# Per-batch completion semaphores for the staged gate stores, and the tail of the attention block that feeds the recurrence

A Trainium2 kernel in raw Bass, reviewed for correctness before it was run.

## The reference

~~~python
import numpy as np
import jax
import jax.numpy as jnp
def _softmax(x, axis=-1):
    return jax.nn.softmax(x, axis=axis)
def _gelu(x):
    return jax.nn.gelu(x, approximate=True)
def _silu(x):
    return jax.nn.silu(x)
def _sigmoid(x):
    return jax.nn.sigmoid(x)
def _layernorm(x, axis=-1, eps=1e-05):
    m = jnp.mean(x, axis=axis, keepdims=True)
    v = jnp.var(x, axis=axis, keepdims=True)
    return (x - m) / jnp.sqrt(v + eps)
def _scatter_add(tgt, idx, src, axis=0):
    return tgt.at[idx].add(src)
def _segment_sum(src, seg, n):
    return jax.ops.segment_sum(src, seg, n)
kernel_name = 'mk_cond_resid_d4_seqx_r4_20ee24'
def setup_inputs(seed: int=0):
    np.random.seed(seed)
    _w = jnp.asarray
    def _rec_inputs():
        import jax
        import jax.numpy as jnp
        _rk = jax.random.key(seed)
        x = -0.0003929 + 0.9999 * jax.random.normal(jax.random.fold_in(_rk, 1), (4, 512, 512), jnp.float32)
        _lenS = 512 - jax.random.randint(jax.random.fold_in(_rk, 7), (4,), 0, max(1, 512 // 4) + 1, jnp.int32)
        _lenS2 = 512 - jax.random.randint(jax.random.fold_in(_rk, 8), (4,), 0, max(1, 512 // 4) + 1, jnp.int32)
        cond_2048 = 0.00782532 + 1.00527 * jax.random.normal(jax.random.fold_in(_rk, 11), (4, 512), jnp.float32)
        return (x, cond_2048)
    x, cond_2048 = _rec_inputs()
    def _L0_cond_setup():
        import jax, jax.numpy as jnp
        import numpy as np
        HEADS = 16
        EPS = 1e-06
        def _rms_norm(x, g):
            xf = x.astype(jnp.float32)
            y = xf * jax.lax.rsqrt(jnp.mean(xf * xf, axis=-1, keepdims=True) + EPS)
            return y.astype(x.dtype) * g
        key = jax.random.key(seed)
        ks = jax.random.split(key, 6)
        b, n, dim, emb_dim = (4, 512, 512, 512)
        d_head = dim // HEADS
        return {'x': jax.random.normal(ks[0], (b, n, dim), jnp.float32), 'emb': jax.random.normal(ks[1], (b, 1, emb_dim), jnp.float32), 'W_emb': jax.random.normal(ks[2], (emb_dim, 2 * dim), jnp.float32) * emb_dim ** (-0.5), 'b_emb': jnp.zeros((2 * dim,), jnp.float32), 'g_norm': jnp.ones((dim,), jnp.float32), 'W_qkv': jax.random.normal(ks[3], (dim, 3 * dim), jnp.float32) * dim ** (-0.5), 'g_q': jnp.ones((d_head,), jnp.float32), 'g_k': jnp.ones((d_head,), jnp.float32), 'W_out': jax.random.normal(ks[4], (dim, dim), jnp.float32) * dim ** (-0.5)}
    _L0_cond_all = _L0_cond_setup()
    _L0_cond_in = {k: v for k, v in _L0_cond_all.items() if k in ('W_emb', 'b_emb', 'g_norm', 'W_qkv', 'g_q', 'g_k', 'W_out')}
    del _L0_cond_all
    def _L1_cond_setup():
        import jax, jax.numpy as jnp
        import numpy as np
        B, T, D = (16, 128, 512)
        key = jax.random.key(seed)
        k0, k1, k2, k3 = jax.random.split(key, 4)
        scale = 1.0 / np.sqrt(D)
        return {'initial_state': jax.random.normal(k0, (B, D), jnp.float32), 'inputs': jax.random.normal(k1, (B, T, D), jnp.float32), 'W_ih': jax.random.normal(k2, (D, 3 * D), jnp.float32) * scale, 'W_hh': jax.random.normal(k3, (D, 3 * D), jnp.float32) * scale, 'b_ih': jnp.zeros((3 * D,), jnp.float32), 'b_hh': jnp.zeros((3 * D,), jnp.float32)}
    _L1_cond_all = _L1_cond_setup()
    _L1_cond_in = {k: v for k, v in _L1_cond_all.items() if k in ('W_ih', 'W_hh', 'b_ih', 'b_hh')}
    del _L1_cond_all
    def _L2_cond_setup():
        import jax, jax.numpy as jnp
        import numpy as np
        key = jax.random.key(seed)
        k1, k2 = jax.random.split(key)
        B, T, C, K = (4, 1024, 512, 4)
        x = jax.random.normal(k1, (B, T, C), dtype=jnp.float32)
        w = jax.random.normal(k2, (K, 1, C), dtype=jnp.float32) * 0.1
        return {'x': x, 'w': w}
    _L2_cond_all = _L2_cond_setup()
    _L2_cond_in = {k: v for k, v in _L2_cond_all.items() if k in ()}
    del _L2_cond_all
    def _L3_cond_setup():
        import jax, jax.numpy as jnp
        import numpy as np
        key = jax.random.key(seed)
        k1, k2, k3 = jax.random.split(key, 3)
        B, L, D, K = (4, 1024, 512, 4)
        x = jax.random.normal(k1, (B, L, D), dtype=jnp.float32)
        w = jax.random.normal(k2, (K, 1, D), dtype=jnp.float32) * 0.1
        b = jax.random.normal(k3, (D,), dtype=jnp.float32) * 0.1
        return {'x': x, 'w': w, 'b': b}
    _L3_cond_all = _L3_cond_setup()
    _L3_cond_in = {k: v for k, v in _L3_cond_all.items() if k in ('b',)}
    del _L3_cond_all
    return {'x': x, 'cond_2048': cond_2048, 'L0_cond_W_emb': _L0_cond_in['W_emb'], 'L0_cond_b_emb': _L0_cond_in['b_emb'], 'L0_cond_g_norm': _L0_cond_in['g_norm'], 'L0_cond_W_qkv': _L0_cond_in['W_qkv'], 'L0_cond_g_q': _L0_cond_in['g_q'], 'L0_cond_g_k': _L0_cond_in['g_k'], 'L0_cond_W_out': _L0_cond_in['W_out'], 'L1_cond_W_ih': _L1_cond_in['W_ih'], 'L1_cond_W_hh': _L1_cond_in['W_hh'], 'L1_cond_b_ih': _L1_cond_in['b_ih'], 'L1_cond_b_hh': _L1_cond_in['b_hh'], 'L3_cond_b': _L3_cond_in['b']}
def reference(x, cond_2048, L0_cond_W_emb, L0_cond_b_emb, L0_cond_g_norm, L0_cond_W_qkv, L0_cond_g_q, L0_cond_g_k, L0_cond_W_out, L1_cond_W_ih, L1_cond_W_hh, L1_cond_b_ih, L1_cond_b_hh, L3_cond_b):
    import jax
    import jax.numpy as jnp
    def _L0_cond_ref(x, emb, W_emb, b_emb, g_norm, W_qkv, g_q, g_k, W_out):
        import jax, jax.numpy as jnp
        import numpy as np
        HEADS = 16
        EPS = 1e-06
        def _rms_norm(x, g):
            xf = x.astype(jnp.float32)
            y = xf * jax.lax.rsqrt(jnp.mean(xf * xf, axis=-1, keepdims=True) + EPS)
            return y.astype(x.dtype) * g
        b, n, dim = x.shape
        h = HEADS
        d = dim // h
        scale_shift = emb @ W_emb + b_emb
        scale, shift = jnp.split(scale_shift, 2, axis=-1)
        xn = _rms_norm(x, g_norm) * (1.0 + scale) + shift
        qkv = xn @ W_qkv
        qkv = qkv.reshape(b, n, 3, h, d)
        q, k, v = jnp.moveaxis(qkv, 2, 0)
        q = jnp.swapaxes(q, 1, 2)
        k = jnp.swapaxes(k, 1, 2)
        v = jnp.swapaxes(v, 1, 2)
        q = _rms_norm(q, g_q)
        k = _rms_norm(k, g_k)
        logits = jnp.einsum('bhqd,bhkd->bhqk', q, k) * d ** (-0.5)
        attn = jax.nn.softmax(logits, axis=-1)
        o = jnp.einsum('bhqk,bhkd->bhqd', attn, v)
        o = jnp.swapaxes(o, 1, 2).reshape(b, n, dim)
        return o + o @ W_out
    def _L1_cond_ref(initial_state, inputs, W_ih, W_hh, b_ih, b_hh):
        import jax, jax.numpy as jnp
        import numpy as np
        B, T, D = (16, 128, 512)
        def cell(h, x):
            gi = x @ W_ih + b_ih
            gh = h @ W_hh + b_hh
            i_r, i_z, i_n = jnp.split(gi, 3, axis=-1)
            h_r, h_z, h_n = jnp.split(gh, 3, axis=-1)
            r = jax.nn.sigmoid(i_r + h_r)
            z = jax.nn.sigmoid(i_z + h_z)
            n = jnp.tanh(i_n + r * h_n)
            h_new = (1.0 - z) * n + z * h
            return (h_new, h_new)
        xs = jnp.swapaxes(inputs, 0, 1)
        _, hs = jax.lax.scan(cell, initial_state, xs)
        return jnp.swapaxes(hs, 0, 1)
    def _L2_cond_ref(x, w):
        import jax, jax.numpy as jnp
        import numpy as np
        K = w.shape[0]
        C = x.shape[-1]
        y = jax.lax.conv_general_dilated(x, w, window_strides=(1,), padding=[(K - 1, 0)], dimension_numbers=('NHC', 'HIO', 'NHC'), feature_group_count=C)
        return y
    def _L3_cond_ref(x, w, b):
        import jax, jax.numpy as jnp
        import numpy as np
        K = w.shape[0]
        D = x.shape[-1]
        y = jax.lax.conv_general_dilated(x, w, window_strides=(1,), padding=[(K - 1, 0)], feature_group_count=D, dimension_numbers=('NWC', 'WIO', 'NWC'))
        return y + b
    x = x + _L0_cond_ref(x, cond_2048[:, None, :], L0_cond_W_emb, L0_cond_b_emb, L0_cond_g_norm, L0_cond_W_qkv, L0_cond_g_q, L0_cond_g_k, L0_cond_W_out)
    x = x + _L1_cond_ref(cond_2048, x, L1_cond_W_ih, L1_cond_W_hh, L1_cond_b_ih, L1_cond_b_hh)
    x = x + _L2_cond_ref(x, cond_2048[:, None, :])
    x = x + _L3_cond_ref(x, cond_2048[:, None, :], L3_cond_b)
    return x
_drawn_inputs = setup_inputs
def setup_inputs(seed=0):
    import zlib
    import numpy as np
    out = dict(_drawn_inputs(seed))
    spreads = {'L0_cond_b_emb': (0.0, 0.1),
     'L0_cond_g_norm': (1.0, 0.2),
     'L0_cond_g_q': (1.0, 0.6),
     'L0_cond_g_k': (1.0, 0.6),
     'L1_cond_b_ih': (0.0, 0.329),
     'L1_cond_b_hh': (0.0, 0.53)}
    factors = {'L3_cond_b': 8.0}
    for name, (base, spread) in spreads.items():
        noise = np.random.default_rng([zlib.crc32(name.encode()), seed]).standard_normal(out[name].shape)
        drawn = base * np.exp(spread * noise) if base else spread * noise
        out[name] = jnp.asarray(drawn.astype(out[name].dtype))
    for name, factor in factors.items():
        out[name] = (out[name] * factor).astype(out[name].dtype)
    return out
~~~

## The kernel before

This version failed with a semaphore race:

~~~text
SemaphoreRace: DVE (I-1705) waits for semaphore $166 g_store >= 16, which can be met by SP (I-74) (incremented it to 16) and also by SP (I-76) (incremented it to 32): on hardware the wait may pass after either.
~~~

Parts that the change does not touch are left out, as marked.

~~~python
import math
import concourse.bass as bass
from concourse import mybir
from contextlib import ExitStack
F32 = mybir.dt.float32
BF16 = mybir.dt.bfloat16
ALU = mybir.AluOpType
ACT = mybir.ActivationFunctionType
AX = mybir.AxisListType
B, T, D, HEADS = 4, 512, 512, 16
P = 128
C = D // P
NG = 4
DH = D // HEADS
TAPS = B
PAD = TAPS - 1
TP = T + PAD
TB = T // P
NI = C * B
EPS = 1e-6
NS = C * B
R_COND, R_GN, R_B3, R_BES, R_BEH, R_BN, R_GQ, R_GK, NR = 0, 4, 5, 6, 7, 8, 9, 10, 11
def build(nc, x, vec, w_emb, w_qk, w_v, w_out, w_rz, w_n, w_hh, b_rz, out):
    with ExitStack() as ctx:
        def sb(name, shape, dt=F32):
            return ctx.enter_context(nc.sbuf_tensor(name, shape, dt))
        def sem(name):
            return ctx.enter_context(nc.semaphore(name))
        ps = ctx.enter_context(nc.psum_tensor("ps", [P, 8 * 512], F32))
        bank = [ps[:, 512 * i:512 * i + 512] for i in range(8)]
        whh = sb("whh", [P, C, 3 * D])
        seq = sb("seq", [P, NI, TP])
        vecT = sb("vecT", [P, C, NR])
        ident = sb("ident", [P, P])
        arena = sb("arena", [P, 36608])
        def at(first, n):
            return arena[:, first:first + n]
        used = [0]
        def take(n):
            used[0] += n
            return at(used[0] - n, n)
        w_all = take(C * 3 * D)
        wqk = w_all[:, 0:8 * D].rearrange("p (c s k n) -> p c s k n", c=C, s=2, k=C)
        wv = w_all[:, 8 * D:12 * D].rearrange("p (k n) -> p k n", k=C)
        wout = take(C * D).rearrange("p (k n) -> p k n", k=C)
        xnT = take(C * T).rearrange("p (c t) -> p c t", c=C)
        v_nat = take(2 * TB * D).rearrange("p (a t n) -> p a t n", a=2, t=TB)
        qT = take(3 * T).rearrange("p (a t) -> p a t", a=3)
        kT = take(3 * T).rearrange("p (a t) -> p a t", a=3)
        raw = take(2 * T).rearrange("p (s t) -> p s t", s=2)
        sqb = take(2 * T).rearrange("p (s t) -> p s t", s=2)
        rnb = take(2 * T).rearrange("p (s t) -> p s t", s=2)
        rsum = take(T)
        xsq = take(C * T).rearrange("p (c t) -> p c t", c=C)
        rxb = take(T)
        NPT = 3
        pT_first = used[0]
        pT = take(NPT * NG * T).rearrange("p (a g t) -> p a g t", a=NPT, g=NG)
        acc = take(NG * T).rearrange("p (g t) -> p g t", g=NG)
        oT = take(2 * C * T).rearrange("p (a c t) -> p a c t", a=2, c=C)
        assert used[0] <= 36608, used
        wemb = at(pT_first, C * 2 * D).rearrange("p (k q G n) -> p k q G n", k=C, q=2, G=NG)
        ones = sb("ones", [P, P])
        onesb = sb("onesb", [P, P])
        ones_h = sb("ones_h", [P, P], BF16)
        ident_h = sb("ident_h", [P, P], BF16)
        top = sb("top", [P, 2, TB * NG])
        top_h = sb("top_h", [P, TB, P], BF16)
        mT = sb("mT", [P, T], BF16)
        modT = sb("modT", [P, 2, C, B])
        sT = sb("sT", [P, 2, C, 32])
        gqs = sb("gqs", [P, 1])
        eps = sb("eps", [P, 1])
        tap = sb("tap", [P, TAPS, NI, 2])
        b3x = sb("b3x", [P, NI, 2])
        seq_cb = seq[:].rearrange("p (c b) t -> p c b t", c=C)
        s_apart = sem("s_apart")
        s_whh, s_wih, s_brz = sem("s_whh"), sem("s_wih"), sem("s_brz")
        PQ, PK, SS, OB = 4, 5, 6, 7
        l_vec, l_emb, l_v, l_out = sem("l_vec"), sem("l_emb"), sem("l_v"), sem("l_out")
        l_x = [sem(f"l_x{b}") for b in range(B)]
        l_qk = [sem(f"l_qk{c}") for c in range(C)]
        d_const, g_const = sem("d_const"), sem("g_const")
        p_emb, d_turn, d_mod, d_wout = sem("p_emb"), sem("d_turn"), sem("d_mod"), sem("d_wout")
        a_xsq, p_xs, a_rx, d_xn, g_xn = sem("a_xsq"), sem("p_xs"), sem("a_rx"), sem("d_xn"), sem("g_xn")
        p_proj, a_raw, a_sq = [[sem(f"{n}_{s}") for s in "qk"] for n in ("p_proj", "a_raw", "a_sq")]
        p_norm, a_ln, a_rn, d_n = [[sem(f"{n}_{s}") for s in "qk"] for n in ("p_norm", "a_ln", "a_rn", "d_n")]
        p_v, a_v, p_out, d_out = sem("p_v"), sem("a_v"), sem("p_out"), sem("d_out")
        p_s, d_max, d_top, p_top, a_top = sem("p_s"), sem("d_max"), sem("d_top"), sem("p_top"), sem("a_top")
        d_hi = sem("d_hi")
        p_st, a_exp, p_pv, g_acc = sem("p_st"), sem("a_exp"), sem("p_pv"), sem("g_acc")
        p_sum, a_lsum, a_rsum, d_o = sem("p_sum"), sem("a_lsum"), sem("a_rsum"), sem("d_o")
        wrz = at(0, 8 * D).rearrange("p (k n) -> p k n", k=C)
        wn = at(8 * D, 4 * D).rearrange("p (k n) -> p k n", k=C)
        n_early = at(8192, C * 3 * P).rearrange("p (c b t) -> p c b t", c=C, b=3)
        gi_n = at(9728, NI * (T + 1)).rearrange("p (i t) -> p i t", i=NI)
        bias_rz = at(18432, 2 * D)
        bias_hh = at(19456, 2 * D)
        stg = (at(20992, 2 * D), at(22016, 2 * D), at(20992, 2 * D), at(6144, 2 * D))
        SLOT, RING, HALF = 384, 16, 8
        ring = at(19456, RING * SLOT).rearrange("p (s n) -> p s n", s=RING)
        gi_d = nc.dram_tensor("gi_d", (B, T, 2 * NG, P), F32).ap()
        s_wn, g_bias, g_sum, g_clear, s_bhn = sem("s_wn"), sem("g_bias"), sem("g_sum"), sem("g_clear"), sem("s_bhn")
        g_unit, g_take, g_store, g_last, g_n = sem("g_unit"), sem("g_take"), sem("g_store"), sem("g_last"), sem("g_n")
        s_ring = [sem("s_ring0"), sem("s_ring1")]
        UNIT = (("n", 0), ("n", 1), (0, 0), (0, 1), ("n", 2), (1, 0), (1, 1), ("n", 3), (2, 0), (2, 1))
        FINAL = (PQ, PK, 0, 1)
        def broadcast(v):
            return v.rearrange("(a n) -> a n", a=1).broadcast_to([P, v.shape[0]])
        def gate_of(c):
            return gi_n.rearrange("p (h b c) t -> p h c b t", h=2, c=2)[:, c // 2, c % 2]
        def load_ring(e, half, first):
            slots = slice(HALF * half, HALF * half + HALF)
            for g in range(NG):
                e.dma_start(ring[32 * g:32 * g + B, slots, 0:2 * P],
                            gi_d[:, first:first + HALF, 2 * g:2 * g + 2, :].rearrange("b t q n -> b t (q n)")
                            ).then_inc(s_ring[half], 16)
        def has_v(n):
            return n < 0 or (n % 4 >= 2 and n // 4 + 1 < B)
        def has_out(n):
            return n >= 4 and n % 4 < 2
        def v_of(n, i):
            return n // 4 + 1, 2 * (n % 2) + i
        def out_of(n, i):
            return n // 4 - 1, 2 * (n % 2) + i
        def has_x(n):
            return n in (1, 5, 9)
        with nc.Block() as block:
            @block.sync
            def _(e):
                e.dma_start(vecT[:].rearrange("p c r -> p (c r)"), vec).then_inc(l_vec, 16)
                e.dma_start(seq_cb[:, :, 0, PAD:TP], x[:, :, 0, :]).then_inc(l_x[0], 16)
                for c in range(2):
                    e.dma_start(wqk[:, c].rearrange("p s k n -> p (s k n)"), w_qk[:, c, :]).then_inc(l_qk[c], 16)
                e.dma_start(wv.rearrange("p k n -> p (k n)"), w_v).then_inc(l_v, 16)
                for c in range(2, C):
                    e.dma_start(wqk[:, c].rearrange("p s k n -> p (s k n)"), w_qk[:, c, :]).then_inc(l_qk[c], 16)
                e.dma_start(seq_cb[:, :, 1, PAD:TP], x[:, :, 1, :]).then_inc(l_x[1], 16)
                e.dma_start(wout.rearrange("p k n -> p (k n)"), w_out).then_inc(l_out, 16)
                for b in range(2, B):
                    e.dma_start(seq_cb[:, :, b, PAD:TP], x[:, :, b, :]).then_inc(l_x[b], 16)
                e.dma_start(whh[:].rearrange("p k n -> p (k n)"), w_hh).then_inc(s_whh, 16)
                e.wait_ge(p_v, TB * B)
                e.dma_start(w_all[:, 8 * D:12 * D], w_n).then_inc(s_wn, 16)
                for s in range(2):
                    e.wait_ge(p_proj[s], NS)
                e.dma_start(w_all[:, 0:8 * D], w_rz).then_inc(s_wih, 16)
                for s in range(2):
                    e.wait_ge(d_n[s], NS)
                e.dma_start(bias_rz, broadcast(b_rz[0:2 * D])).then_inc(g_bias, 16)
                e.dma_start(bias_hh, broadcast(b_rz[2 * D:4 * D])).then_inc(g_bias, 16)
                for b in range(B):
                    if b + 1 < B:
                        e.wait_ge(g_take, UNIT.index((b, 1)) + 1)
                    else:
                        e.wait_ge(g_clear, 1)
                        for g in range(NG):
                            v = b_rz[4 * D + P * g:4 * D + P * g + P]
                            e.dma_start(ring[32 * g:32 * g + B, :, 2 * P:SLOT],
                                        v.rearrange("(a s n) -> a s n", a=1, s=1).broadcast_to([B, RING, P])).then_inc(s_bhn, 16)
                        e.wait_ge(g_take, len(UNIT) + 2)
                    e.dma_start(gi_d[b, 0:P].rearrange("t j n -> t (j n)"), stg[b]).then_inc(g_store, 16)
                e.wait_ge(g_store, 16 * B)
                for half in range(2):
                    load_ring(e, half, HALF * half)
                e.wait_ge(s_bhn, NG * 16)
                e.wait_ge(s_whh, 16)
            @block.gpsimd
            def _(e):
                def wait(sem_, n):
                    e.wait_ge(sem_, n)
                    e.sem_inc(s_apart, 1)
                def add_shift(b):
                    for c in range(C):
                        wait(d_xn, C * b + c + 1)
                        e.tensor_scalar(xnT[:, c], xnT[:, c], modT[:, 1, c, b:b + 1], 0.0, ALU.add, ALU.add
                                        ).then_inc(g_xn, 1)
                def add_first(n):
                    wait(a_exp, 8 * n + 4)
                    if n:
                        wait(p_sum, n)
                    e.tensor_tensor(acc, pT[:, (4 * n) % NPT], pT[:, (4 * n + 1) % NPT], ALU.add).then_inc(g_acc, 1)
                def add_third(n):
                    wait(g_acc, 2 * n + 1)
                    wait(a_exp, 8 * n + 6)
                    e.tensor_tensor(acc, acc, pT[:, (4 * n + 2) % NPT], ALU.add).then_inc(g_acc, 1)
                e.memset(ident[:], 0.0).then_inc(g_const, 1)
                wait(g_const, 1)
                e.affine_select(out=ident[:], in_=ident[:], compare_op=ALU.not_equal, fill=1.0, base=0,
                                pattern=[[-1, P]], channel_multiplier=1).then_inc(g_const, 1)
                e.memset(seq[:, :, 0:PAD], 0.0).then_inc(g_const, 1)
                add_shift(0)
                for n in range(NS):
                    add_first(n)
                    if has_x(n):
                        add_shift(n // 4 + 1)
                    add_third(n)
            @block.scalar
            def _(e):
                def squares_x(b):
                    e.wait_ge(l_x[b], 16)
                    if b:
                        e.wait_ge(p_xs, C * b)
                    for c in range(C):
                        e.activation(xsq[:, c], seq_cb[:, c, b, PAD:TP], ACT.Square).then_inc(a_xsq, 1)
                def rms_x(b):
                    e.wait_ge(p_xs, C * b + C)
                    if b:
                        e.wait_ge(d_xn, C * b)
                    e.activation(rxb, bank[SS], ACT.Ln, bias=eps[:], scale=1.0 / D).then_inc(a_rx, 1)
                    e.wait_ge(a_rx, 2 * b + 1)
                    e.activation(rxb, rxb, ACT.Exp, scale=-0.5).then_inc(a_rx, 1)
                def keep(s, n):
                    e.wait_ge(p_proj[s], n + 1)
                    if n:
                        e.wait_ge(d_n[s], n)
                    e.activation(raw[:, s], bank[PQ + s], ACT.Copy).then_inc(a_raw[s], 1)
                    if n:
                        e.wait_ge(p_norm[s], n)
                    e.activation(sqb[:, s], bank[PQ + s], ACT.Square).then_inc(a_sq[s], 1)
                def rms(s, n):
                    e.wait_ge(p_norm[s], n + 1)
                    e.activation(rnb[:, s], bank[SS], ACT.Ln, bias=eps[:], scale=1.0 / DH).then_inc(a_ln[s], 1)
                    e.wait_ge(a_ln[s], n + 1)
                    e.activation(rnb[:, s], rnb[:, s], ACT.Exp, scale=-0.5).then_inc(a_rn[s], 1)
                def values(n, i):
                    b, t = v_of(n, i)
                    e.wait_ge(p_v, TB * b + t + 1)
                    if b >= 2:
                        e.wait_ge(p_pv, 4 * C * (b - 1))
                    e.activation(v_nat[:, b % 2, t], bank[PQ + i], ACT.Copy).then_inc(a_v, 1)
                def tops(n):
                    e.wait_ge(p_top, n + 1)
                    e.activation(mT[:], bank[SS], ACT.Copy).then_inc(a_top, 1)
                def exponentials(n, j):
                    i = 4 * n + j
                    if i >= NPT:
                        e.wait_ge(p_pv, i - NPT + 1)
                        m, k = divmod(i - NPT, 4)
                        if k < 3:
                            e.wait_ge(g_acc, 2 * m + (2 if k == 2 else 1))
                        else:
                            e.wait_ge(p_sum, m + 1)
                    for h in range(2):
                        e.wait_ge(p_st, 2 * i + h + 1)
                        e.activation(pT[:, i % NPT, 2 * h:2 * h + 2].rearrange("p g t -> p (g t)"),
                                     ps[:, 1024 * h:1024 * h + 1024], ACT.Exp).then_inc(a_exp, 1)
                def invert(n):
                    e.wait_ge(p_sum, n + 1)
                    if n:
                        e.wait_ge(d_o, n)
                    e.activation(rsum, bank[SS], ACT.Ln).then_inc(a_lsum, 1)
                    e.wait_ge(a_lsum, n + 1)
                    e.activation(rsum, rsum, ACT.Exp, scale=-1.0).then_inc(a_rsum, 1)
# ... lines 255 to 266 left out
                keep(1, 1)
                rms(0, 1)
                values(-1, 0)
                rms(1, 1)
                values(-1, 1)
                for n in range(NS):
                    tops(n)
                    if has_v(n - 1) and n:
                        values(n - 1, 1)
                    if n:
                        invert(n - 1)
                    exponentials(n, 0)
                    if has_x(n):
                        squares_x(n // 4 + 1)
                    if n + 2 < NS:
                        keep(0, n + 2)
                    if has_x(n):
                        rms_x(n // 4 + 1)
                    exponentials(n, 1)
                    if n + 2 < NS:
                        keep(1, n + 2)
                        rms(0, n + 2)
                    exponentials(n, 2)
                    if n + 2 < NS:
                        rms(1, n + 2)
                    if has_v(n):
                        values(n, 0)
                    exponentials(n, 3)
                invert(NS - 1)
                e.preload_act_table_set("sigmoid_and_others")
                e.wait_ge(p_pv, 4 * NS)
                e.wait_ge(g_take, UNIT.index(("n", C - 1)) + 1)
                for c in range(C):
                    e.activation(gate_of(c)[:, 0:3, 0:P], n_early[:, c], ACT.Identity, bias=vecT[:, c, R_BN:R_BN + 1])
                for c in range(C):
                    e.wait_ge(g_n, c + 1)
                    e.activation(gate_of(c)[:, 3, 0:P], bank[SS][:, P * c:P * c + P], ACT.Identity,
                                 bias=vecT[:, c, R_BN:R_BN + 1])
            @block.vector
            def _(e):
                def scale_x(b):
                    e.wait_ge(a_rx, 2 * b + 2)
                    if b:
                        for s in range(2):
                            e.wait_ge(p_proj[s], C * b)
                        e.wait_ge(p_v, TB * b)
                    for c in range(C):
                        e.scalar_tensor_tensor(xnT[:, c], seq_cb[:, c, b, PAD:TP], modT[:, 0, c, b:b + 1], rxb,
                                               ALU.mult, ALU.mult).then_inc(d_xn, 1)
                def norm(s, n):
                    g = (gqs[:], vecT[:, 0, R_GK:R_GK + 1])[s]
                    e.wait_ge(a_rn[s], n + 1)
                    if n >= 3:
                        e.wait_ge(p_st, 8 * (n - 3) + 8)
                    e.scalar_tensor_tensor((qT, kT)[s][:, n % 3], raw[:, s], g, rnb[:, s], ALU.mult, ALU.mult
                                           ).then_inc(d_n[s], 1)
                def maxima(n, j):
                    e.wait_ge(p_s, 4 * n + j + 1)
                    for h in range(2):
                        e.tensor_reduce(top[:, n % 2, NG * j + 2 * h:NG * j + 2 * h + 2],
                                        ps[:, 1024 * h:1024 * h + 1024].rearrange("p (g n) -> p g n", g=2),
                                        AX.X, ALU.max).then_inc(d_max, 1)
                def split(n):
                    m = top[:, n % 2].rearrange("p (t g) -> p t g", t=TB)
                    th = top_h[:].rearrange("p t (g i) -> p t g i", g=NG)
                    e.wait_ge(d_max, 8 * n + 8)
                    if n:
                        e.wait_ge(p_top, n)
                    e.tensor_scalar(th[:, :, :, 0], m, -1.0, None, ALU.mult).then_inc(d_hi, 1)
                    e.wait_ge(d_hi, n + 1)
                    e.scalar_tensor_tensor(th[:, :, :, 1], m, -1.0, th[:, :, :, 0], ALU.mult, ALU.subtract
                                           ).then_inc(d_top, 1)
                def heads_out(n):
                    b, c = divmod(n, C)
                    e.wait_ge(a_rsum, n + 1)
                    if b >= 2:
                        e.wait_ge(p_out, C * (b - 1))
                    e.tensor_tensor(oT[:, b % 2, c], bank[OB], rsum, ALU.mult).then_inc(d_o, 1)
                def add_out(n, i):
                    b, c = out_of(n, i)
                    e.wait_ge(p_out, C * b + c + 1)
                    e.tensor_tensor(seq_cb[:, c, b, PAD:TP], seq_cb[:, c, b, PAD:TP], bank[PQ + i], ALU.add
                                    ).then_inc(d_out, 1)
                def take(u):
                    e.wait_ge(g_unit, u + 1)
                    b, q = UNIT[u]
                    if b == "n":
                        e.tensor_copy(n_early[:, q].rearrange("p b t -> p (b t)"), bank[PQ + u % 2][:, 0:3 * P]
                                      ).then_inc(g_take, 1)
                    else:
                        if b == 2 and q == 0:
                            e.wait_ge(g_store, 16)
                        part = slice(D * q, D * q + D)
                        e.tensor_tensor(stg[b][:, part], bank[PQ + u % 2], bias_rz[:, part], ALU.add).then_inc(g_take, 1)
                def sum_biases():
                    e.wait_ge(g_bias, 32)
                    e.tensor_tensor(bias_rz, bias_rz, bias_hh, ALU.add).then_inc(g_sum, 1)
                    e.wait_ge(g_sum, 1)
                k = d_const
                e.memset(eps[:], EPS).then_inc(k, 1)
                e.memset(ones[:], 1.0).then_inc(k, 1)
                e.memset(ones_h[:], 1.0).then_inc(k, 1)
                e.memset(bank[PQ][:, 0:256], 0.0).then_inc(k, 1)
                e.memset(onesb[:], 0.0).then_inc(k, 1)
                e.memset(top_h[:], 0.0).then_inc(k, 1)
                e.wait_ge(k, 6)
                for g in range(NG):
                    q = slice(32 * g, 32 * g + 32)
                    e.memset(onesb[q, q], 1.0).then_inc(k, 1)
                e.wait_ge(g_const, 2)
                e.tensor_copy(ident_h[:], ident[:]).then_inc(k, 1)
                e.wait_ge(l_vec, 16)
                e.tensor_scalar(gqs[:], vecT[:, 0, R_GQ:R_GQ + 1], float(DH) ** -0.5, None, ALU.mult).then_inc(k, 1)
                e.wait_ge(p_emb, 1)
                e.transpose(sT[:], bank[PQ][:, 0:256].rearrange("p (q c i) -> p q c i", q=2, c=C)).then_inc(d_turn, 1)
                e.wait_ge(d_turn, 1)
                for q, r in enumerate((R_BES, R_BEH)):
                    e.tensor_tensor(modT[:, q], sT[:, q, :, 0:B], vecT[:, :, r:r + 1].broadcast_to([P, C, B]), ALU.add
                                    ).then_inc(d_mod, 1)
                e.wait_ge(d_mod, 2)
                e.scalar_tensor_tensor(modT[:, 0], modT[:, 0], 1.0, vecT[:, :, R_GN:R_GN + 1].broadcast_to([P, C, B]),
                                       ALU.add, ALU.mult).then_inc(d_mod, 1)
                e.wait_ge(d_mod, 3)
                scale_x(0)
                for s in range(2):
                    norm(s, 0)
                for j in range(2):
                    maxima(0, j)
                norm(0, 1)
                maxima(0, 2)
                norm(1, 1)
                maxima(0, 3)
                split(0)
                e.wait_ge(l_out, 16)
                for c in range(C):
                    d = wout[:, c, P * c:P * c + P]
                    e.tensor_tensor(d, d, ident[:], ALU.add).then_inc(d_wout, 1)
                for s in range(2):
                    for c in range(C):
                        e.tensor_copy(tap[:, :, B * c:B * c + B, s], vecT[:, c, 0:TAPS].rearrange("p (k a) -> p k a", a=1)
                                      .broadcast_to([P, TAPS, B]))
                        e.tensor_copy(b3x[:, B * c:B * c + B, s], vecT[:, c, R_B3:R_B3 + 1].broadcast_to([P, B]))
                for n in range(NS):
                    if n + 1 < NS:
                        maxima(n + 1, 0)
                    if has_out(n - 1):
                        add_out(n - 1, 1)
                    if n:
                        heads_out(n - 1)
                    if n + 1 < NS:
                        maxima(n + 1, 1)
                        if n + 2 == NS:
                            take(0)
                        maxima(n + 1, 2)
                    if n + 2 < NS:
                        norm(0, n + 2)
                    if has_x(n):
                        scale_x(n // 4 + 1)
                    if n + 2 == NS:
                        take(1)
                        sum_biases()
                        take(2)
                    if n + 1 < NS:
                        maxima(n + 1, 3)
                        split(n + 1)
                    if n + 2 < NS:
                        norm(1, n + 2)
                    if has_out(n):
                        add_out(n, 0)
                for u in range(3, len(UNIT)):
                    take(u)
                heads_out(NS - 1)
                e.wait_ge(g_store, 16 * 3)
                e.memset(ring.rearrange("p s n -> p (s n)"), 0.0).then_inc(g_clear, 1)
                for c in range(C):
                    e.wait_ge(p_out, C * (B - 1) + c + 1)
                    e.tensor_tensor(seq_cb[:, c, B - 1, PAD:TP], seq_cb[:, c, B - 1, PAD:TP], bank[FINAL[c]], ALU.add
                                    ).then_inc(d_out, 1)
                for q in range(2):
                    part = slice(D * q, D * q + D)
                    e.wait_ge(g_last, q + 1)
                    e.tensor_tensor(stg[B - 1][:, part], bank[2 + q], bias_rz[:, part], ALU.add).then_inc(g_take, 1)
                e.wait_ge(p_pv, 4 * NS)
                e.memset(gi_n[:, :, T], 0.0)
            @block.tensor
            def _(e):
                def product(dst, w, v, start, stop):
                    for g in range(NG):
                        rows = slice(32 * g, 32 * g + 32)
                        last = e.matmul(dst[rows], w[:, rows], v, start=start, stop=stop)
                    return last
                def sums_x(b):
                    if b == 0:
                        e.wait_ge(d_const, 4)
                    else:
                        e.wait_ge(a_lsum, 4 * (b - 1) + 1)
                    for k in range(C):
                        e.wait_ge(a_xsq, C * b + k + 1)
                        product(bank[SS], ones[:], xsq[:, k], k == 0, k == C - 1).then_inc(p_xs, 1)
                def project(s, n, chunks):
                    b, c = divmod(n, C)
                    for k in chunks:
                        if k == 0:
                            if b == 0:
                                e.wait_ge(l_qk[c], 16)
                            if c == 0:
                                e.wait_ge(g_xn, C * b + C)
                            free(e, n - 3, s, n)
                        last = product(bank[PQ + s], wqk[:, c, s, k], xnT[:, k], k == 0, k == C - 1)
                        if k == C - 1:
                            last.then_inc(p_proj[s], 1)
                def free(e, m, i, n):
                    if m >= -2 and has_v(m):
                        b, t = v_of(m, i)
                        e.wait_ge(a_v, TB * b + t + 1)
                    elif has_out(m):
                        b, c = out_of(m, i)
                        e.wait_ge(d_out, C * b + c + 1)
                    elif n >= 1:
                        e.wait_ge(a_sq[i], n)
                def norm(s, n):
                    if s:
                        e.wait_ge(a_ln[0], n + 1)
                    elif n >= 3:
                        e.wait_ge(a_lsum, n - 2)
                    elif n == 2:
                        e.wait_ge(a_top, 1)
                    elif n == 1:
                        e.wait_ge(a_ln[1], 1)
                    else:
                        e.wait_ge(a_rx, 1)
                    if n >= 3 and s == 0 and has_x(n - 2):
                        e.wait_ge(a_rx, 2 * ((n - 2) // 4 + 1) + 1)
                    e.wait_ge(a_sq[s], n + 1)
                    product(bank[SS], onesb[:], sqb[:, s], True, True).then_inc(p_norm[s], 1)
                def value_tile(n, i, chunks):
                    b, t = v_of(n, i)
                    for k in chunks:
                        if k == 0:
                            if b == 0 and t == 0:
                                e.wait_ge(l_v, 16)
                            e.wait_ge(a_sq[i], n + 3)
                        last = product(bank[PQ + i], xnT[:, k, P * t:P * t + P], wv[:, k], k == 0, k == C - 1)
                        if k == C - 1:
                            last.then_inc(p_v, 1)
                def out_tile(n, i, chunks):
                    b, c = out_of(n, i)
                    for k in chunks:
                        if k == 0:
                            if b == 0 and c == 0:
                                e.wait_ge(d_wout, C)
                            if c == 0:
                                e.wait_ge(d_o, C * b + C)
                            if n + 2 < NS:
                                e.wait_ge(a_sq[i], n + 3)
                            else:
                                free(e, 13 if n == NS else n - 1, i, 0)
                        last = product(bank[PQ + i], wout[:, k, P * c:P * c + P], oT[:, b % 2, k], k == 0, k == C - 1)
                        if k == C - 1:
                            last.then_inc(p_out, 1)
                def tile_x(n, i, chunks):
                    if has_v(n):
                        value_tile(n, i, chunks)
                    elif has_out(n):
# ... lines 531 to 543 left out
                def gates(first, last):
                    rows = slice(PAD, PAD + P)
                    for p in range(first, last):
# ... lines 547 to 553 left out
                        if u >= 2 and k == 0:
                            e.wait_ge(g_take, u - 1)
                        if b == "n":
                            done = product(bank[PQ + u % 2][:, 0:3 * P], wn[:, k, P * q:P * q + P], seq[:, B * k:B * k + 3, rows],
# ... lines 558 to 561 left out
                        if k == C - 1:
                            done.then_inc(g_unit, 1)
                def out_last(c, chunks):
                    for k in chunks:
                        if k == 0 and c < 2:
                            e.wait_ge(g_take, len(UNIT) - 1 + c)
                        if k == 0 and c >= 2:
                            e.wait_ge(a_exp, 8 * NS)
# ... lines 570 to 574 left out
                def gates_last():
                    rows = slice(PAD, PAD + P)
                    for q in range(2):
                        for k in range(C):
                            if q == 0:
                                e.wait_ge(d_out, C * (B - 1) + k + 1)
                            done = product(bank[2 + q], seq[:, B * k + B - 1, rows], wrz[:, k, D * q:D * q + D], k == 0, k == C - 1)
                        done.then_inc(g_last, 1)
                    for c in range(C):
                        for k in range(C):
                            done = product(bank[SS][:, P * c:P * c + P], wn[:, k, P * c:P * c + P], seq[:, B * k + B - 1, rows],
                                           k == 0, k == C - 1)
                        done.then_inc(g_n, 1)
                def turn_tops(n):
                    if n + 1 < NS:
# ... lines 590 to 742 left out
        NH = NI // 2
        HS = 3 * NH
# ... lines 745 to 753 left out
        moving = tile([P, C, P])
        st = {n: sem(n) for n in ("s_clear", "s_open", "s_h", "s_rn", "s_z", "s_tr", "s_sig", "s_pre",
                                  "s_tanh", "s_seed_rn", "s_seed_z", "s_x3", "s_pool", "s_part", "s_taken")}
        s_kept = [sem("s_kept0"), sem("s_kept1")]
        s_moving = [sem(f"s_moving{k}") for k in range(C)]
        RN, RZ, FB = (0, 1), (2, 3), 4
        N_CLEAR = 9
        TILE_BLOCKS = B * 2 * NG + C * B
        def h_of(u, h):
            return hb[:, u, h, 0:HS].rearrange("p (i s) -> p i s", s=3)[:, :, 2]
        POOL_OPS = 9
        s_store = sem("out_store")
        stores = [(P * i, P) for i in range(TB - 1)] + [(T - P, 64), (T - 64, 32), (T - 32, 32)]
        def store(e, first, n):
            e.wait_ge(st["s_pool"], POOL_OPS * ((first + n) // 2))
            e.dma_start(out[:, :, first:first + n], seq[:, :, first:first + n]).then_inc(s_store, 16)
        with nc.Block() as block:
            @block.sync
            def _(e):
# ... lines 773 to 788 left out
                for tile_ in range(TB - 1):
                    for i in range(TILE_BLOCKS):
# ... lines 791 to 795 left out
                        if i < B * 2 * NG:
                            b, j = divmod(i, 2 * NG)
                            e.wait_ge(st["s_taken"], q + 2)
                            e.dma_start(gi_d[b, P * (tile_ + 1):P * (tile_ + 2), j, :], blk[:, j % 2]).then_inc(s_kept[j % 2], 16)
                        if i % 4 == 3:
                            next_half(first)
# ... lines 802 to 1050 left out
_INS = ['x', 'cond_2048', 'L0_cond_W_emb', 'L0_cond_b_emb', 'L0_cond_g_norm', 'L0_cond_W_qkv', 'L0_cond_g_q',
        'L0_cond_g_k', 'L0_cond_W_out', 'L1_cond_W_ih', 'L1_cond_W_hh', 'L1_cond_b_ih', 'L1_cond_b_hh', 'L3_cond_b']
def kernel(**inputs):
# ... lines 1054 to 1065 left out
    def by_head(g):
        return np.broadcast_to(np.tile(g, NG)[:, None], (P, C))
# ... lines 1068 to 1086 left out
    for name, a in laid.items():
        a = np.ascontiguousarray(a)
        arrays[f"in_{name}"] = a
        args.append(nc.dram_tensor(f"in_{name}", a.shape, mybir.dt.from_np(a.dtype), kind="ExternalInput").ap())
    args.append(nc.dram_tensor("out_0", (P, NI, T), F32, kind="ExternalOutput").ap())
# ... lines 1092 to 1095 left out
~~~

## The change

The input gates of the first 128 time steps are computed while attention drains. The r and z gates are staged in SBUF, stored batch by batch to a DRAM buffer, and read back into a ring for the recurrent loop. The change gives each batch's store its own completion semaphore in place of one shared counter, so each wait names the store it depends on. The vector engine waits for batch 0 before reusing its staging buffer and for batches 0 to 2 before clearing the ring. The sync queue waits for all four stores before it loads the ring.

~~~diff
--- before.py
+++ after.py
@@ -100,9 +100,10 @@
         SLOT, RING, HALF = 384, 16, 8
         ring = at(19456, RING * SLOT).rearrange("p (s n) -> p s n", s=RING)
         gi_d = nc.dram_tensor("gi_d", (B, T, 2 * NG, P), F32).ap()
         s_wn, g_bias, g_sum, g_clear, s_bhn = sem("s_wn"), sem("g_bias"), sem("g_sum"), sem("g_clear"), sem("s_bhn")
-        g_unit, g_take, g_store, g_last, g_n = sem("g_unit"), sem("g_take"), sem("g_store"), sem("g_last"), sem("g_n")
+        g_unit, g_take, g_last, g_n = sem("g_unit"), sem("g_take"), sem("g_last"), sem("g_n")
+        g_store = [sem(f"g_store{b}") for b in range(B)]
         s_ring = [sem("s_ring0"), sem("s_ring1")]
         UNIT = (("n", 0), ("n", 1), (0, 0), (0, 1), ("n", 2), (1, 0), (1, 1), ("n", 3), (2, 0), (2, 1))
         FINAL = (PQ, PK, 0, 1)
         def broadcast(v):
@@ -158,10 +159,11 @@
                             v = b_rz[4 * D + P * g:4 * D + P * g + P]
                             e.dma_start(ring[32 * g:32 * g + B, :, 2 * P:SLOT],
                                         v.rearrange("(a s n) -> a s n", a=1, s=1).broadcast_to([B, RING, P])).then_inc(s_bhn, 16)
                         e.wait_ge(g_take, len(UNIT) + 2)
-                    e.dma_start(gi_d[b, 0:P].rearrange("t j n -> t (j n)"), stg[b]).then_inc(g_store, 16)
-                e.wait_ge(g_store, 16 * B)
+                    e.dma_start(gi_d[b, 0:P].rearrange("t j n -> t (j n)"), stg[b]).then_inc(g_store[b], 16)
+                for b in range(B):
+                    e.wait_ge(g_store[b], 16)
                 for half in range(2):
                     load_ring(e, half, HALF * half)
                 e.wait_ge(s_bhn, NG * 16)
                 e.wait_ge(s_whh, 16)
@@ -354,9 +356,9 @@
                         e.tensor_copy(n_early[:, q].rearrange("p b t -> p (b t)"), bank[PQ + u % 2][:, 0:3 * P]
                                       ).then_inc(g_take, 1)
                     else:
                         if b == 2 and q == 0:
-                            e.wait_ge(g_store, 16)
+                            e.wait_ge(g_store[0], 16)
                         part = slice(D * q, D * q + D)
                         e.tensor_tensor(stg[b][:, part], bank[PQ + u % 2], bias_rz[:, part], ALU.add).then_inc(g_take, 1)
                 def sum_biases():
                     e.wait_ge(g_bias, 32)
@@ -435,9 +437,10 @@
                         add_out(n, 0)
                 for u in range(3, len(UNIT)):
                     take(u)
                 heads_out(NS - 1)
-                e.wait_ge(g_store, 16 * 3)
+                for b in range(B - 1):
+                    e.wait_ge(g_store[b], 16)
                 e.memset(ring.rearrange("p s n -> p (s n)"), 0.0).then_inc(g_clear, 1)
                 for c in range(C):
                     e.wait_ge(p_out, C * (B - 1) + c + 1)
                     e.tensor_tensor(seq_cb[:, c, B - 1, PAD:TP], seq_cb[:, c, B - 1, PAD:TP], bank[FINAL[c]], ALU.add
~~~

## The check

The check is the build for the chip, then a run in the instruction-level simulator with its race detector on. The run must end, and the outputs must be finite and agree with the reference within bounds. The ways it can end:

A. it passes
B. a data race: two accesses to the same memory (SBUF, PSUM or DRAM) that nothing orders, a PSUM bank conflict among them
C. a semaphore race: a wait that different increments can meet, or an increment or clear that is not ordered with a wait and can change what the wait sees
D. deadlock or hang: instructions wait on each other for ever, whether the build finds the cycle, the simulator stops, or the run times out
E. NaN or inf turns up in an output or on the way
F. wrong values: finite, but they differ from the reference by more than the check allows
G. a read of memory that was never written or still holds another tile's data, or an access out of bounds
H. the build refuses the kernel: no space, an operand or instruction that the hardware rules do not allow, or a check of the builder such as low-precision accumulation
I. the chip stops the program with an error

## The review, before the run

**The changed semaphores.** Each `g_store[b]` receives one increment of 16, and every wait on it asks for 16, so only one increment can meet a wait. The old ambiguity, where stores 0 and 1 shared a counter, is gone. The list adds three semaphores. About 70 are declared here and about 22 are visible later, well below 256. No user of the old scalar is visible.

**Staging buffers.** `stg[0]` and `stg[2]` share 20992..22016.
- Unit 8, `(2, 0)`, waits for `g_store[0]` before overwriting. Unit 9 follows on the same engine.
- `stg[3]` at 6144..7168 lies over `wout`. DVE has waited for `p_out` 16 and for `g_last` before writing it.

**Ring clear.** The ring covers 19456..25600: `bias_hh`/`rnb`, `rsum`, `xsq`/`stg[0..2]`, `rxb` and `pT[0]`.
- The three store waits release `stg`.
- `heads_out(15)` waits for `a_rsum`, which follows `p_sum` 16 and so the last readers of `pT[0]`. This assumes the hidden sum follows the last PV product, as `heads_out` already needs.
- `bias_rz` at 18432 survives. `gi_n` ends at 17936 and does not touch it.

**Progress.** SP waits for `g_take` 4, 7 and 10, then `g_clear`, then 12.
- DVE produces ten takes, then the clear, then two more takes.
- Take 8 needs only store 0, which needs `g_take` 4. There is no cycle.

**DRAM.** `load_ring` reads `gi_d` after all four store waits. The bias columns `2 * P:SLOT` are disjoint from the gate columns.

**Other shared counters.** `g_bias` is awaited at its full 32 and `s_bhn` at its full 64.

**PSUM at the tail.** The failed run stopped at DVE's wait before unit 8, so code that runs later may not have been exercised.
- `out_last` uses banks PQ, PK, 0 and 1. It waits for `g_take` 9 and 10, and for `a_exp` 128.
- The r and z products of `gates_last` go to banks 2 and 3, one whole bank per increment of `g_last`. DVE therefore reads bank 2 while PE writes bank 3.

**Least trusted place: the n gate of the last batch.** PE runs four groups into one bank, `product(bank[SS][:, P * c:P * c + P], ...)`. It raises `g_n` after each group and goes on to the next group with no wait.

ScalarE executes `e.wait_ge(g_n, c + 1)` and reads `bank[SS][:, P * c:P * c + P]`. The columns are disjoint, but 4 × 128 fp32 is exactly one 2 KiB bank. `product` writes all four 32-partition quadrants, and the activation reads all 128 partitions.

After `g_n` reaches 1, ScalarE reads columns 0..127 while PE writes columns 128..255. Nothing orders the read of group c against the writes of group c+1; only the last group has no PE writer behind it.

The Trainium skill's PSUM page says that two engines on one bank and quadrant collide even at disjoint columns, and that the hardware does not stall to prevent it. The overlap is likely in time too. After `invert(NS - 1)` ScalarE has a table load and four short `n_early` activations to finish first, while PE must pass the output products, `d_out` and both r/z groups. ScalarE is therefore probably already waiting when the first group ends.

Elsewhere in the visible code a bank is handed over whole: PQ/PK alternate by unit, score halves take two banks each, and `FINAL` names four banks. A wait for `g_n` at C before the first read, or separate banks, would close this.

**Numerics.** The four SS groups run one after another, so a later start flag does not spoil a finished sum. The change touches no arithmetic.

**Remaining doubt.** The detector may compare only bytes, in which case this passes. Much of the second block is hidden.

Chances: A 31%, B 51%, C 5%, D 3%, E 1%, F 5%, G 2%, H 1%, I 1%.

Forecast: B

## The result

The version failed with a data race.

~~~text
RaceCondition: Single-core race (core 0)
WRITE(arena) without proper synchronization with prior op READ(arena) which is DVE instruction #283, but this WRITE is only synchronized with DVE instructions through #282.
Prior Instruction I-1713 : DVE TensorTensor wait:S[p_out]>=8 out=[dt.float32@arena_set+35328:[[36608, 128], [1, 512]]] in=[dt.float32@ps_set+3584:[[4096, 128], [1, 512]], dt.float32@arena_set+20480:[[36608, 128], [1, 512]]] op=AluOpType.mult  update:S[d_o]++1
Current Instruction I-1717 : DVE Memset wait:S[g_store2]>=16 out=[dt.float32@arena_set+19456:[[36608, 128], [1, 6144]]] mode=Const constant=0  update:S[g_clear]++1
~~~

## The repair

A later version passed the same check. Against the failing version:

~~~diff
--- before.py
+++ after.py
@@ -294,20 +294,20 @@
                     if has_v(n):
                         values(n, 0)
                     exponentials(n, 3)
                 invert(NS - 1)
                 e.preload_act_table_set("sigmoid_and_others")
                 e.wait_ge(p_pv, 4 * NS)
                 e.wait_ge(g_take, UNIT.index(("n", C - 1)) + 1)
                 for c in range(C):
                     e.activation(gate_of(c)[:, 0:3, 0:P], n_early[:, c], ACT.Identity, bias=vecT[:, c, R_BN:R_BN + 1])
+                e.wait_ge(g_n, C)
                 for c in range(C):
-                    e.wait_ge(g_n, c + 1)
                     e.activation(gate_of(c)[:, 3, 0:P], bank[SS][:, P * c:P * c + P], ACT.Identity,
                                  bias=vecT[:, c, R_BN:R_BN + 1])
             @block.vector
             def _(e):
                 def scale_x(b):
                     e.wait_ge(a_rx, 2 * b + 2)
                     if b:
                         for s in range(2):
                             e.wait_ge(p_proj[s], C * b)
@@ -434,18 +434,19 @@
                     if n + 2 < NS:
                         norm(1, n + 2)
                     if has_out(n):
                         add_out(n, 0)
                 for u in range(3, len(UNIT)):
                     take(u)
                 heads_out(NS - 1)
                 for b in range(B - 1):
                     e.wait_ge(g_store[b], 16)
+                e.wait_ge(d_o, NS)
                 e.memset(ring.rearrange("p s n -> p (s n)"), 0.0).then_inc(g_clear, 1)
                 for c in range(C):
                     e.wait_ge(p_out, C * (B - 1) + c + 1)
                     e.tensor_tensor(seq_cb[:, c, B - 1, PAD:TP], seq_cb[:, c, B - 1, PAD:TP], bank[FINAL[c]], ALU.add
                                     ).then_inc(d_out, 1)
                 for q in range(2):
                     part = slice(D * q, D * q + D)
                     e.wait_ge(g_last, q + 1)
                     e.tensor_tensor(stg[B - 1][:, part], bank[2 + q], bias_rz[:, part], ALU.add).then_inc(g_take, 1)
~~~

## Which parts matter

Each of these was run through the same check:

- only the part of the repair at lines 303 to 304 (from `for c in range(C):`) of the failing version: failed with a data race, as before
- only the part of the repair at lines 443 to 443 (from `e.memset(ring.rearrange("p s n -> p (s n)"), 0.0).then_inc(g_clear, 1)`) of the failing version: failed with a data race ("PsumBankConflict: PSUM bank conflict (core 0): Activation READ(ps) and the earlier PE WRITE(ps) both use PSUM bank 6, partitions 0-31, and nothing orders them: the earlier instruction is PE instruction #2861 and engine Activation is only synchronized with PE instructions through #2848. Two engines may not access one 2048-byte PSUM bank within the same 32-partition quadrant at the same time, reads included and whether or not their bytes overlap (here partitions 0-31 on PE and 0-127 on Activation): the bank is one single-ported RAM per partition and the ha")

## Why

**The fault.** DVE's last `heads_out` call is `heads_out(NS - 1)`. That call runs `e.tensor_tensor(oT[:, b % 2, c], bank[OB], rsum, ALU.mult).then_inc(d_o, 1)`. The next engine instruction is `e.memset(ring.rearrange("p s n -> p (s n)"), 0.0)`. In between stand only the three waits on `g_store`.

Adding up the `take` calls puts `rsum` at columns 20480..20992. The ring starts at 19456 and is 16 × 384 = 6144 long, so it ends at 25600. The memset therefore overwrites what `heads_out` reads.

The message agrees with this count:
- I-1713 reads `arena_set+20480`, which is `rsum`.
- It writes offset 35328. `oT` starts at 31744, so this is `oT[:, 1, 3]`.
- Its wait is `p_out` >= 8, which is `C * (b - 1)` for b = 3. It is `heads_out(15)`.

**Why DVE is covered only through #282.** The detector asks for a completion semaphore between these two instructions, although both are on DVE. What the memset knows about earlier DVE work comes through `g_store[2]`. SP issues store 2 after `g_take` >= `UNIT.index((2, 1)) + 1` = 10. The tenth increment comes from `take(9)`, the last take before `heads_out(15)`. The chain from `take(9)` through SP and the store to the memset covers everything up to `take(9)` and stops one instruction short. `heads_out(15)` raises `d_o` to 16, but nothing on DVE waits for that value before the memset.

**Where it came from.** The earlier version had the same order, `heads_out(NS - 1)`, a `g_store` wait, then the memset, and no `d_o` wait. Its run stopped at I-1705, before these instructions. By reading, then, the new `g_store[b]` list did not create the race; with the semaphore race gone, the check got far enough to report it.

**A second race behind it.** With only the memset part of the repair, the check reports a PSUM bank conflict on bank 6, which is `SS`. PE writes four column groups of one bank in `gates_last`. ScalarE starts reading group c at `e.wait_ge(g_n, c + 1)` while PE goes on to the next group.

A group is 4 × 4 = 16 matmuls with no waits inside. ScalarE is synchronised through #2848, which fits the end of a group. #2861 is then the 13th matmul of the next one, k = 3 and g = 0, which writes partitions 0-31 as the message says. Which group it was is not settled.

**What the repair does.** `e.wait_ge(d_o, NS)` makes the memset wait until all 16 `heads_out` have completed, the last reader of `rsum` included. It supplies the missing order. `e.wait_ge(g_n, C)`, moved in front of the loop, makes ScalarE wait for all four groups before its first read, so PE has finished those writes. That is a cure too, paid for by the lost overlap.

Each part was run alone and each failed. The ScalarE part alone left a data race as before. The DVE part alone uncovered the bank conflict. Both are needed, and only the DVE part removes the reported message.

**Not settled.** Whether the old shared `g_store` version would have failed at the memset, had its semaphore race been passed, was not run.

## On a chip

No harm from the reported race is shown: the Trainium skill's VectorE page measures stale data for a same-engine read after a write, and does not measure a write after a read. By that page a memset takes one cycle per element, and `rsum` lies 1024 columns into this one while `heads_out` reads only 512, so harm looks unlikely; this is reasoning, not run. The bank conflict behind it can do harm: the skill's PSUM page gives error status 1004 and wrong data for engines that overlap in one bank and quadrant, even at disjoint columns.

## The review in hindsight

The letter was right, but the race that fired first was missed. Under "Ring clear" the review listed `rsum` among the ranges the memset covers. It then released `stg`, and `pT[0]` with "`heads_out(15)` waits for `a_rsum`, which follows `p_sum` 16 and so the last readers of `pT[0]`."

That step serves for `pT[0]`, but it uses `heads_out(15)` only as evidence about other engines. The review does not ask what `heads_out(15)` itself reads, and so leaves `rsum` unchecked. Its own line has `bank[OB], rsum, ALU.mult`.

The visible code showed both halves. Elsewhere DVE waits on its own semaphores between dependent instructions: `d_turn`, `d_hi`, `g_sum`. Following `g_store[2]` back to `g_take` 10 would have shown that the chain ends at `take(9)`.

The place named as least trusted, the n gate of the last batch in `bank[SS]`, was a real fault. The run with only the memset part failed on exactly that conflict, and the first of the review's two proposed cures, waiting for `g_n` at C before the first read, is the one in the repair. The remark that code behind the old failure might not have been exercised was also sound.

## What to carry to other kernels

When a buffer is laid over older ones, list every old buffer in its range and find the last reader and writer of each on every engine, including the instruction just before on the same engine. This check wanted a completion wait there too, so trace what each wait covers back to the exact increment. When a change removes the first failure, review the code behind it as new, since two further races stood there here. Hand a PSUM bank from one engine to another whole, because disjoint columns of one bank still conflict where the two engines share a 32-partition quadrant.
